# A change to a kernel

A Trainium2 kernel in raw Bass. Each change is traced through the code before it is run; then its result is given, and at the end why.

## The inputs

From the reference program:

~~~python
kernel_name = 'mk_macaron_d1_jaxref_r8_90f93d'
~~~

The reference program's inputs, by name, type and shape:

~~~text
L0_attn_input_sequence: float32 [4, 1024, 128]
L0_attn_Wk: float32 [128, 128]
L0_attn_bk: float32 [128]
L0_attn_gk: float32 [128]
L0_attn_betak: float32 [128]
L0_attn_Wq: float32 [128, 128]
L0_attn_bq: float32 [128]
L0_attn_gq: float32 [128]
L0_attn_betaq: float32 [128]
L0_attn_Wv: float32 [128, 128]
L0_attn_bv: float32 [128]
L0_attn_gv: float32 [128]
L0_attn_betav: float32 [128]
L0_ffn_wqkv: float32 [2, 128, 1536]
L0_ffn_q_scale: float32 [2, 64]
L0_ffn_k_scale: float32 [2, 64]
L0_ffn_wo: float32 [2, 512, 128]
L0_ffn_ln_g: float32 [2, 128]
L0_ffn_ln_b: float32 [2, 128]
L0_ffn_w1: float32 [2, 128, 682]
L0_ffn_b1: float32 [2, 682]
L0_ffn_w2: float32 [2, 341, 128]
L0_ffn_b2: float32 [2, 128]
~~~

## The kernel

This version passes the check below. Parts that the changes do not touch are left out, as marked.

~~~python
from contextlib import ExitStack
import numpy as np
import concourse.bass as bass
from concourse import mybir
ALU = mybir.AluOpType
ACT = mybir.ActivationFunctionType
AX = mybir.AxisListType.X
F32 = mybir.dt.float32
BF16 = mybir.dt.bfloat16
P = 128
DIM = 128
HEADS = 8
DH = 64
WIN = 64
INNER = HEADS * DH
HID = DIM * 4 * 2 // 3
DEPTH = 2
SEQS = 4
SLEN = 1024
TILES = SLEN // P
ITERS = DEPTH * SEQS
NT = ITERS * TILES
PAIRS = HEADS // 2
CH = [(0, 128), (128, 128), (256, HID - 256)]
EPS = 1e-5
QK_SCALE = float(DH) ** 0.5
HALF = TILES // 2
LOAD, TH, QKV, TQK, ATT, WO, FFN_IN = 0, 1, 2, 3, 4, 5, 6
BURST = TILES + FFN_IN - 1
LAST = (ITERS - 1) * TILES + BURST
class Tile:
    def __init__(self, it, c, stack):
        self.it, self.c = it, c
        self.i = c % TILES
        self.first = stack * NT
    def count(self, back=0, every=1, unit=1):
        c = self.c - back + self.first
        k = (c // every + 1) * unit
        return k if self.it is None else self.it * (TILES // every * unit) + k
    def loads(self):
        k = self.c // TILES
        layer = (k if self.it is None else self.it + k) // SEQS
        return layer + (self.first // NT * DEPTH + 1)
def need(eng, sem, count):
    if not isinstance(count, int) or count > 0:
        eng.wait_ge(sem, count)
def pipeline(eng, step, stack):
    def tile_of(it, g):
        def f(skew):
            c = g - skew
            if it is None and not 0 <= c < NT:
                return None
            return Tile(it, c, stack)
        return f
    def burst_of(it, g):
        if (g - BURST) % TILES or (it is None and g < BURST):
            return None
        n = (g - BURST) // TILES + stack * ITERS
        return n if it is None else it + n
    for g in range(TILES):
        step(tile_of(None, g), burst_of(None, g))
    with eng.Fori(1, ITERS) as it:
        for j in range(TILES):
            step(tile_of(it, j), burst_of(it, j))
    for g in range(NT, LAST + 1):
        step(tile_of(None, g), burst_of(None, g))
def build(nc, x_in, w_attn, b_attn, kq_gain, v_gain, wqkv, qk_gain, wo_in, ln_gb, w1_in, b1_in, w2_in,
          b2_in, rope_in, mask_in, ident_in, out):
    stream = nc.dram_tensor("stream", [DEPTH + 1, SEQS, SLEN + 1, DIM], F32, kind="Internal").ap()
    mid = nc.dram_tensor("mid", [SEQS, SLEN, DIM], F32, kind="Internal").ap()
    with ExitStack() as ctx:
        def sb(name, shape, dt=F32):
            return ctx.enter_context(nc.sbuf_tensor(name, shape, dt))
        def ps(name, cols):
            return ctx.enter_context(nc.psum_tensor(name, [P, cols], F32))
        def sem(name):
            return ctx.enter_context(nc.semaphore(name))
        def sems(name, n):
            return [sem(f"{name}{k}") for k in range(n)]
        ident = sb("ident", [P, P])
        ident_b = sb("ident_b", [P, P], BF16)
        mask_f = sb("mask_f", [P, 2, P])
        mask_b = sb("mask_b", [P, 2, P], BF16)
# ... lines 84 to 116 left out
        qgain = sb("qgain", [P, 2, HEADS])
        rope_c = sb("rope_c", [P, 2 * INNER])
        rope_s = sb("rope_s", [P, 2 * INNER])
        q_r = sb("q_r", [P, 2, INNER])
        k_a = sb("k_a", [P, INNER])
        k_r = sb("k_r", [P, 2, INNER])
        qT = sb("qT", [P, 2, PAIRS, P])
        kT = sb("kT", [P, 2, PAIRS, 2, P])
        v_own = sb("v_own", [P, 4, INNER])
        v_prev = sb("v_prev", [P, 4, INNER])
        top = sb("top", [P, 2, HEADS])
        shift = sb("shift", [P, 2, HEADS])
        probs = sb("probs", [P, 2, HEADS, P])
        psums = sb("psums", [P, 2, HEADS])
# ... lines 131 to 155 left out
        QK = ps("QK", 1024)
        VB = ps("VB", 512)
        SC = ps("SC", 1024)
        TT = ps("TT", 1024)
        OB = ps("OB", 512)
# ... lines 161 to 175 left out
        s_k = sem("s_k")
        s_v = sem("s_v")
        s_sq = sem("s_sq")
# ... lines 179 to 185 left out
        s_rot = sem("s_rot")
        s_qr = sem("s_qr")
        s_ka = sem("s_ka")
        s_kr = sem("s_kr")
        s_tqk = sem("s_tqk")
        s_qT = sem("s_qT")
        s_kT = sem("s_kT")
        s_s = sem("s_s")
        s_mx = sem("s_mx")
        s_sh = sem("s_sh")
        s_p = sem("s_p")
        s_tp = sem("s_tp")
# ... lines 198 to 200 left out
        s_rsum = sem("s_rsum")
# ... lines 202 to 208 left out
        s_st2 = sem("s_st2")
# ... lines 210 to 219 left out
        s_xn = sem("s_xn")
# ... lines 221 to 249 left out
        def banks(k):
            src = TT if k % 2 == 0 else QK
            return src[:, 0:512], src[:, 512:1024]
        def qk(ap):
            return ap.rearrange("p (t h d) -> p t h d", t=2, d=DH)
        def rows(ap):
            return ap.rearrange("(t p) c -> p t c", p=P)
        def stack_done(eng, stack):
            eng.wait_ge(s_st, (stack + 1) * ITERS * 32 + 16)
# ... lines 259 to 283 left out
            def load_rope(l, i):
                sp.dma_start(rope[:, i], rope_all[:, l, i]).then_inc(s_rope[i], 16)
            def load_ffn(l):
                sp.dma_start(w_1[:], w_1all[:, l]).then_inc(s_ffnw, 16)
                sp.dma_start(b_1[:], b_1all[:, l]).then_inc(s_ffnw, 16)
                sp.dma_start(b_2[:], b_2all[:, l]).then_inc(s_ffnw, 16)
                for c, (at, n) in enumerate(CH):
                    sp.dma_start(w_2[0:n, c, :], w2_in[l, at:at + n, :]).then_inc(s_ffnw, 16)
            def load_qkv(l):
                sp.dma_start(w_qkv[:], wqkv[l]).then_inc(s_qkvw, 16)
            def load_wo(l):
                sp.dma_start(w_o[:], wo_in[l].rearrange("(c p) n -> p c n", p=P)).then_inc(s_wow, 16)
            def loads(t, l, s):
                i, k = t.i, t.i % 4
                base = P * i
                sp.dma_start(x_att[:, i, :], stream[l, s, base + 1:base + 1 + P, :]).then_inc(s_x[i], 16)
                sp.dma_start(h[:, k, 0:64], stream[l, s, base + 1:base + 1 + P, 0:64]).then_inc(s_h[k], 16)
                sp.dma_start(h[:, k, 64:128], stream[l, s, base:base + P, 64:128]).then_inc(s_h[k], 16)
# ... lines 302 to 314 left out
            def store(l, s, n):
                for half in range(2):
                    need(sp, s_xn, n * 2 + (half + 1))
                    a, b = half * HALF, (half + 1) * HALF
                    sp.dma_start(rows(stream[l + 1, s, 1 + a * P:1 + b * P, :]), x_new[:, a:b, :]).then_inc(s_st, 16)
# ... lines 320 to 323 left out
                        def tile(skew):
                            n = j - skew + c
                            return Tile(it, n, k) if it is not None or 0 <= n < NT else None
# ... lines 327 to 339 left out
                def wait_tile(s_, n, unit=1):
                    need(sp, s_, (n + k * NT + 1) * unit)
# ... lines 342 to 350 left out
                def rope_after(i):
                    def do():
                        wait_tile(s_rot, m + i)
                        load_rope(1, i)
                    return do
                iteration(None, m, 0, SEQS - 1, 0, SEQS - 2,
                          [(i + 3, rope_after(i)) for i in range(TILES - 3)])
                def after_qkv():
                    wait_tile(s_v, m + TILES - 1)
                    load_qkv(1)
                def after_wo():
                    wait_tile(s_y, m + TILES - 1)
                    load_wo(1)
# ... lines 364 to 393 left out
        def _(pe):
            mm = nc.tensor.matmul
            def transpose(dst, src):
                return nc.tensor.transpose(dst, src, ident[:])
            pe.wait_ge(s_w, N_CONST)
# ... lines 399 to 402 left out
                        k = (l * 2 + g) * 3 + c
                        last = mm(VB[0:n, k:k + 1], w_1raw[:, l, g * HID + at:g * HID + at + n],
                                  ln_gb_sb[:, 1, l:l + 1], start=True, stop=True)
            last.then_inc(s_b1mm, 1)
            pe.wait_ge(s_b1, 1)
            def step(stack):
                def f(tile, burst):
                    if t := tile(QKV):
                        i, b = t.i, t.i % 2
                        if i == 0:
                            pe.wait_ge(s_qkvw, t.loads() * 16)
                        pe.wait_ge(s_hT, t.count())
                        need(pe, s_rot, t.count(back=1))
                        need(pe, s_sq, t.count(back=1))
                        for m, signal in ((0, s_q), (1, s_k)):
                            mm(QK[:, m * 512:m * 512 + 512], hT[:, b, :], w_qkv[:, m * 512:m * 512 + 512],
                               start=True, stop=True).then_inc(signal, 1)
                        if t2 := tile(FFN_IN + 1):
                            pe.wait_ge(s_h2T, t2.count())
                        mm(VB[:], hT[:, b, :], w_qkv[:, 1024:1536], start=True, stop=True).then_inc(s_v, 1)
                    if t := tile(WO):
                        if t.i == 0:
                            pe.wait_ge(s_wow, t.loads() * 16)
                        pe.wait_ge(s_oT, t.count())
                        for c in range(PAIRS):
                            last = mm(OB[:, 0:DIM], oT[:, c, :], w_o[:, c, :], start=(c == 0), stop=(c == PAIRS - 1))
                        last.then_inc(s_y, 1)
                    if t := tile(ATT):
                        b = t.i % 2
                        pe.wait_ge(s_p, t.count())
                        pe.wait_ge(s_qT, t.count())
                        pe.wait_ge(s_kT, t.count())
                        for hd in range(HEADS):
                            last = transpose(TT[:, hd * P:hd * P + P], probs[:, b, hd, :])
                        last.then_inc(s_tp, 1)
                    if t := tile(TH):
                        pe.wait_ge(s_h[t.i % 4], t.count(every=4, unit=32))
                        need(pe, s_vown, t.count(back=1))
                        need(pe, s_hT, t.count(back=1))
                        transpose(VB[:, 0:P], h[:, t.i % 4, :]).then_inc(s_th, 1)
                    if t := tile(FFN_IN):
                        pe.wait_ge(s_h2n, t.count())
                        if t2 := tile(QKV):
                            pe.wait_ge(s_vown, t2.count())
                        else:
                            pe.wait_ge(s_h2T, t.count(back=1))
                        transpose(VB[:, P:2 * P], h2n[:, t.i % 2, :]).then_inc(s_th2, 1)
                    if t := tile(ATT):
                        b = t.i % 2
                        pe.wait_ge(s_pTv, t.count())
                        pe.wait_ge(s_pTa, t.count())
                        need(pe, s_xm, t.count(back=1))
                        pe.wait_ge(s_vlo[b], t.count(every=2, unit=16))
                        if t.it is not None or t.c > 0:
                            pe.wait_ge(s_vup[1 - b], t.count(back=1, every=2, unit=16))
                        for w, v in ((0, v_prev), (1, v_own)):
                            for hd in range(HEADS):
                                last = mm(OB[64 * w:64 * w + 64, hd * DH:hd * DH + DH],
                                          pT[:, hd, 64 * w:64 * w + 64], v[:, t.i % 4, hd * DH:hd * DH + DH],
                                          start=True, stop=True)
                        last.then_inc(s_o, 1)
                    if t := tile(TQK):
                        b = t.i % 2
                        pe.wait_ge(s_qr, t.count())
                        pe.wait_ge(s_kr, t.count())
                        for m, src in ((0, q_r), (1, k_r)):
                            for c in range(PAIRS):
                                last = transpose(TT[:, m * 512 + c * P:m * 512 + c * P + P], src[:, b, c * P:c * P + P])
                        last.then_inc(s_tqk, 1)
                    if t := tile(ATT):
                        pe.wait_ge(s_on, t.count())
                        for c in range(PAIRS):
                            last = transpose(OB[:, c * P:c * P + P], o_n[:, c * P:c * P + P])
                        last.then_inc(s_to, 1)
                    if t := tile(TQK):
                        i, b = t.i, t.i % 2
                        need(pe, s_p, t.count(back=1))
                        m = 1 if i == 0 else 0
                        for bank in range(2):
                            mm(SC[:, bank * 512:bank * 512 + 512], ident_b[:],
                               mask_b[:, m:m + 1, :].to_broadcast([P, 4, P]), start=True, stop=False,
                               skip_group_check=True)
                        pe.wait_ge(s_qT, t.count())
                        pe.wait_ge(s_kT, t.count())
                        sc = SC[:, :].rearrange("q (c e b k) -> q c e b k", c=PAIRS, e=2, b=2)
                        for c in range(PAIRS):
                            last = mm(sc[:, c, :, 0, :], qT[:, b, c, :], kT[:, b, c, :, 0:64],
                                      start=False, stop=True, skip_group_check=True)
                        for c in range(PAIRS):
                            if i:
                                last = mm(sc[0:64, c, :, 1, :], qT[:, b, c, 0:64], kT[:, 1 - b, c, :, 64:128],
                                          start=False, stop=True, skip_group_check=True)
                        for c in range(PAIRS):
                            last = mm(sc[64:128, c, :, 1, :], qT[:, b, c, 64:128], kT[:, b, c, :, 64:128],
                                      start=False, stop=True, skip_group_check=True)
                        last.then_inc(s_s, 1)
                    if burst is not None:
                        ffn(tile, burst)
                return f
            def ffn(tile, n):
                last_in = tile(FFN_IN)
                pe.wait_ge(s_h2T, last_in.count())
                pe.wait_ge(s_ffnw, last_in.loads() * 96)
                if t := tile(QKV):
                    pe.wait_ge(s_rot, t.count())
                    pe.wait_ge(s_sq, t.count())
                if t := tile(TQK):
                    pe.wait_ge(s_kT, t.count())
                def w1_pair(k):
                    half, c = divmod(k, 3)
                    at, m = CH[c]
                    a, g = banks(k)
                    if k >= 2:
                        pe.wait_ge(s_act2, n * 6 + (k - 1))
                    rhs = h2T[:, half * 512:half * 512 + 512]
                    mm(g[0:m], w_1[:, HID + at:HID + at + m], rhs, start=True, stop=True)
                    mm(a[0:m], w_1[:, at:at + m], rhs, start=True, stop=True).then_inc(s_w1, 1)
                def w2_half(half):
                    dst = VB if half == 0 else OB
                    pe.wait_ge(s_act2, n * 6 + (3 * half + 3))
                    if half == 0:
                        if t := tile(TH):
                            pe.wait_ge(s_hT, t.count())
                    elif t := tile(ATT):
                        pe.wait_ge(s_oT, t.count())
                    for q in range(HALF):
                        for c, (at, m) in enumerate(CH):
                            last = mm(dst[:, q * DIM:q * DIM + DIM], act2[0:m, half, c, q * P:q * P + P],
                                      w_2[0:m, c, :], start=(c == 0), stop=(c == 2))
                    last.then_inc(s_w2, 1)
                for k in range(4):
                    w1_pair(k)
                w2_half(0)
                w1_pair(4)
                w1_pair(5)
                w2_half(1)
                pe.wait_ge(s_xn, n * 2 + 2)
            pipeline(pe, step(0), 0)
            stack_done(pe, 0)
            with pe.Fori(0, SEQS) as s:
                pe.wait_ge(g_y, s * 2 + (SEQS + 1))
                for i in range(TILES):
                    last = transpose(TT[:, i * P:i * P + P], x_new[:, i, :])
                last.then_inc(g_ty, 1)
                pe.wait_ge(g_yT, s + 1)
                for i in range(TILES):
                    if i >= 2:
                        pe.wait_ge(g_z, s * TILES + (i - 1))
                    mm(QK[:, i % 2 * 512:i % 2 * 512 + 384], h2T[:, i * P:i * P + P],
                       w_kqv[:, :, :].rearrange("p a b -> p (a b)"), start=True, stop=True).then_inc(g_pr, 1)
                zn = act2[:].rearrange("p a b c -> p (a b c)").rearrange("p (i m) -> p i m", i=TILES)
                pe.wait_ge(g_zn, s + 1)
# ... lines 555 to 591 left out
        def _(dve):
# ... lines 593 to 615 left out
            last.then_inc(s_b1, 1)
            def stats(src, n, slot0=0):
                for k in range(n):
                    last = v.bn_stats(st_g[:, slot0 + k, :], src(k))
                return last
            def stats_fence(n):
                dve.wait_ge(g_st, n * 2 - 1)
                v.tensor_copy(fence[:], zeros[:, 0:1]).then_inc(g_st, 1)
            def aggregate(n):
                for k in range(n):
                    last = v.bn_aggr(mv_g[:, k, :], st_g[:, k, :])
                return last
            def layer_norm(src, dst, n_st, n_rs):
                stats(lambda k: src[:, k, :], TILES).then_inc(g_st, 1)
                stats_fence(n_st)
                aggregate(TILES).then_inc(g_mv, 1)
                dve.wait_ge(g_rs, n_rs)
                for k in range(TILES):
                    last = v.tensor_scalar(dst[:, k, :], src[:, k, :], mv_g[:, k, 0:1], rs_g[:, k:k + 1],
                                           ALU.subtract, ALU.mult)
                return last
            for s in range(SEQS):
                dve.wait_ge(g_ld, 16 * (s + 1))
                need(dve, g_sto, 16 * s)
                layer_norm(x_att, x_new, s + 1, s + 1).then_inc(g_y, 1)
            def step(tile, burst):
                if t := tile(FFN_IN):
                    b, k = t.i % 2, t.i % 4
                    dve.wait_ge(s_h2[k], t.count(every=4, unit=48))
                    v.bn_stats(st2[:, b, :], h2[:, k, :]).then_inc(s_st2, 1)
                if t := tile(ATT):
                    b = t.i % 2
                    dve.wait_ge(s_s, t.count())
                    v.tensor_reduce(top[:, b, :], SC[:, :].rearrange("q (h k) -> q h k", h=HEADS), AX, ALU.max).then_inc(s_mx, 1)
                    dve.wait_ge(s_mx, t.count())
                    dve.wait_ge(s_qg, t.count())
                    if t2 := tile(FFN_IN):
                        dve.wait_ge(s_st2, t2.count())
                    v.scalar_tensor_tensor(out=shift[:, b, :], in0=top[:, b, :], scalar=-1.0, in1=qgain[:, b, :],
                                           op0=ALU.mult, op1=ALU.mult).then_inc(s_sh, 1)
                if t := tile(FFN_IN):
                    b = t.i % 2
                    if not tile(ATT):
                        dve.wait_ge(s_st2, t.count())
                    v.bn_aggr(mv2[:, b, :], st2[:, b, :]).then_inc(s_mv2, 1)
                if t := tile(QKV):
# ... lines 662 to 665 left out
                    for m, signal in ((0, s_q), (1, s_k)):
# ... lines 667 to 671 left out
                        for half in range(2):
                            a, o = 32 * half, 32 * (1 - half)
                            last = v.tensor_tensor(qk(rope_s[:])[:, m, :, a:a + 32], src[:, :, o:o + 32],
                                                   sin[:, :, a:a + 32].to_broadcast([P, HEADS, 32]), ALU.mult)
                    last.then_inc(s_rot, 1)
                if t := tile(FFN_IN):
                    b, k = t.i % 2, t.i % 4
                    dve.wait_ge(s_rs2, t.count())
                    need(dve, s_th2, t.count(back=2))
                    v.tensor_scalar(h2n[:, b, :], h2[:, k, :], mv2[:, b, 0:1], rstd2[:, b, :],
                                    ALU.subtract, ALU.mult).then_inc(s_h2n, 1)
                if t := tile(WO):
                    i, b = t.i, t.i % 2
                    dve.wait_ge(s_y, t.count())
                    dve.wait_ge(s_x[i], t.count(every=TILES, unit=16))
                    need(dve, s_xb2, t.count(back=2))
                    v.tensor_tensor(x_mid[:, i, :], OB[:, 0:DIM], x_att[:, i, :], ALU.add).then_inc(s_xm, 1)
                if t := tile(ATT):
                    dve.wait_ge(s_tp, t.count())
                    need(dve, s_o, t.count(back=1))
                    v.tensor_copy(pT[:, 0:4, :], TT[:, 0:512].rearrange("k (h q) -> k h q", h=4)).then_inc(s_pTv, 1)
                if t := tile(QKV):
                    b = t.i % 2
                    dve.wait_ge(s_sq, t.count())
                    need(dve, s_rn, t.count(back=2))
                    v.tensor_reduce(norm2[:, b, :], sq[:].rearrange("p (h d) -> p h d", d=DH), AX, ALU.add).then_inc(s_n2, 1)
                    dve.wait_ge(s_n2, t.count())
                    v.tensor_scalar(clip2[:, b, :], norm2[:, b, :], 1e-24, None, ALU.max).then_inc(s_cl, 1)
                if t := tile(ATT):
                    b = t.i % 2
                    v.reciprocal(rsums[:, b, :], psums[:, b, :]).then_inc(s_rsum, 1)
                    dve.wait_ge(s_rsum, t.count())
                    dve.wait_ge(s_o, t.count())
                    need(dve, s_to, t.count(back=1))
                    v.tensor_tensor(o_n[:].rearrange("q (h d) -> q h d", h=HEADS),
                                    OB[:, :].rearrange("q (h d) -> q h d", h=HEADS),
                                    rsums[:, b, :].unsqueeze(2).to_broadcast([P, HEADS, DH]), ALU.mult).then_inc(s_on, 1)
                if burst is not None:
                    n = burst
                    for k in range(6):
# ... lines 712 to 714 left out
                        v.scalar_tensor_tensor(out=act2[0:m, half, c, :], in0=banks(k)[0][0:m], scalar=b_1[0:m, c:c + 1],
                                               in1=gelu[0:m, k % 2, :], op0=ALU.add, op1=ALU.mult).then_inc(s_act2, 1)
                        if k == 3 or k == 5:
                            half = k // 4
                            dve.wait_ge(s_w2, n * 2 + (half + 1))
                            if half == 0:
                                dve.wait_ge(s_xb2, tile(FFN_IN).count())
                                dve.wait_ge(s_st, n * 32 + 16)
                            src = (VB if half == 0 else OB)[:, :].rearrange("p (t c) -> p t c", t=HALF)
                            v.tensor_tensor(x_new[:, half * HALF:half * HALF + HALF, :], src,
                                            x_b2[:, half * HALF:half * HALF + HALF, :], ALU.add).then_inc(s_xn, 1)
            pipeline(dve, step, 0)
            stack_done(dve, 0)
            with dve.Fori(0, SEQS) as s:
# ... lines 729 to 748 left out
                for i in range(TILES + 1):
# ... lines 750 to 755 left out
                    if i:
# ... lines 757 to 761 left out
                        v.tensor_copy((pT2 if b else pT)[:, 0:4, :],
                                      TT[:, 0:512].rearrange("k (h q) -> k h q", h=4)).then_inc(g_pTv, 1)
                        v.reciprocal(rl_g[:, b:b + 1], sm_g[:, b:b + 1]).then_inc(g_rl, 1)
                        dve.wait_ge(g_rl, s * TILES + (k + 1))
# ... lines 766 to 768 left out
                        v.scalar_tensor_tensor(out=x_2[:, k, :], in0=(OB if b else VB)[:, 0:DIM], scalar=rl_g[:, b:b + 1],
                                               in1=sq[:, k * DIM:k * DIM + DIM], op0=ALU.mult, op1=ALU.add).then_inc(g_x2, 1)
                dve.wait_ge(g_x2, s * TILES + TILES)
                layer_norm(x_2, x_new, s * 3 + (SEQS + 3), s * 3 + (SEQS + 3)).then_inc(g_y, 1)
            pipeline(dve, step, 1)
            for s in range(SEQS):
                dve.wait_ge(g_ld, SEQS * 16 + SEQS * 32 + (s + 1) * 32)
                dve.wait_ge(g_sto, (SEQS * 3 + s) * 16)
                v.scalar_tensor_tensor(out=x_new[:].rearrange("p t c -> p (t c)"), in0=x_b2[:].rearrange("p t c -> p (t c)"),
                                       scalar=0.5, in1=x_att[:].rearrange("p t c -> p (t c)"),
                                       op0=ALU.mult, op1=ALU.add).then_inc(g_x2, 1)
        @block.scalar
        def _(act):
            def copy(dst, src):
                return nc.scalar.activation(dst, src, ACT.Copy)
            def step(tile, burst):
                if t := tile(ATT):
                    b = t.i % 2
                    act.wait_ge(s_sh, t.count())
                    need(act, s_tp, t.count(back=2))
                    need(act, s_rsum, t.count(back=2))
                    for hd in range(HEADS):
                        last = nc.scalar.activation(probs[:, b, hd, :], SC[:, hd * P:hd * P + P], ACT.Exp,
                                                    bias=shift[:, b, hd:hd + 1], scale=qgain[:, b, hd:hd + 1],
                                                    accum_out=psums[:, b, hd:hd + 1])
                    last.then_inc(s_p, 1)
                if t := tile(QKV):
                    b = t.i % 2
                    act.wait_ge(s_v, t.count())
                    need(act, s_o, t.count(back=3))
                    if t.it is not None or t.c >= 2:
                        act.wait_ge(s_vlo[b], t.count(back=2, every=2, unit=16))
                        act.wait_ge(s_vup[b], t.count(back=2, every=2, unit=16))
                    copy(v_own[:, t.i % 4, :], VB[:]).then_inc(s_vown, 1)
                    act.wait_ge(s_k, t.count())
                    need(act, s_n2, t.count(back=1))
                    act.wait_ge(s_rot, t.count())
                    nc.scalar.activation(sq[:], QK[:], ACT.Square).then_inc(s_sq, 1)
                if t := tile(ATT):
                    act.wait_ge(s_tp, t.count())
                    need(act, s_o, t.count(back=1))
                    copy(pT[:, 4:8, :], TT[:, 512:1024].rearrange("k (h q) -> k h q", h=4)).then_inc(s_pTa, 1)
                if t := tile(TH):
                    act.wait_ge(s_th, t.count())
                    if t2 := tile(FFN_IN):
                        act.wait_ge(s_th2, t2.count())
                    need(act, s_v, t.count(back=2))
                    copy(hT[:, t.i % 2, :], VB[:, 0:P]).then_inc(s_hT, 1)
                if t := tile(FFN_IN):
                    act.wait_ge(s_th2, t.count())
                    copy(h2T[:, t.i * P:t.i * P + P], VB[:, P:2 * P]).then_inc(s_h2T, 1)
                if t := tile(TQK):
                    b = t.i % 2
                    act.wait_ge(s_tqk, t.count())
                    need(act, s_s, t.count(back=1))
                    copy(qT[:, b], TT[:, 0:512].rearrange("d (c t) -> d c t", c=PAIRS)).then_inc(s_qT, 1)
                    for e in range(2):
                        last = copy(kT[64 * e:64 * e + 64, b, :, e, :],
                                    TT[64 * e:64 * e + 64, 512:1024].rearrange("d (c t) -> d c t", c=PAIRS))
                    last.then_inc(s_kT, 1)
                if t := tile(ATT):
                    act.wait_ge(s_to, t.count())
                    need(act, s_y, t.count(back=1))
                    copy(oT[:], OB[:].rearrange("d (c t) -> d c t", c=PAIRS)).then_inc(s_oT, 1)
                if burst is not None:
                    n = burst
                    for k in range(6):
                        c = k % 3
                        m = CH[c][1]
                        act.wait_ge(s_w1, n * 6 + (k + 1))
                        if k >= 2:
                            act.wait_ge(s_act2, n * 6 + (k - 1))
                        nc.scalar.activation(gelu[0:m, k % 2, :], banks(k)[1][0:m], ACT.Gelu,
                                             bias=b_1[0:m, 3 + c:4 + c]).then_inc(s_gelu, 1)
            act.wait_ge(s_zero, ZEROED)
            pipeline(act, step, 0)
            stack_done(act, 0)
            with act.Fori(0, SEQS) as s:
                act.wait_ge(g_ty, s + 1)
                copy(h2T[:], TT[:]).then_inc(g_yT, 1)
                for m, src, dst in ((0, TT, rope_c), (1, SC, rope_s)):
                    act.wait_ge(g_tk, s * 2 + (m + 1))
                    nc.scalar.activation(dst[:], src[:], ACT.Identity, bias=kq_gb[:, 2 * m + 1:2 * m + 2],
                                         scale=kq_gb[:, 2 * m:2 * m + 1]).then_inc(g_kT, 1)
                for i in range(TILES + 1):
                    if i < TILES:
# ... lines 855 to 861 left out
                    if i:
# ... lines 863 to 867 left out
                        copy((pT2 if b else pT)[:, 4:8, :],
                             TT[:, 512:1024].rearrange("k (h q) -> k h q", h=4)).then_inc(g_pTa, 1)
            pipeline(act, step, 1)
        @block.gpsimd
        def _(pool):
            g = nc.gpsimd
            pool.wait_ge(s_w, N_CONST)
            for l in range(DEPTH):
                last = g.tensor_scalar(w_1all[:, l, :], w_1raw[:, l, :], ln_gb_sb[:, 0, l:l + 1], None, ALU.mult)
            last.then_inc(s_fold, 1)
            pool.wait_ge(s_zero, ZEROED)
            def rstd(n, mv_count, ve_count):
                need(pool, g_mv, mv_count)
                g.tensor_tensor(ve_g[:, 0:n], mv_g[:, 0:n, 1], epsilon[:, 0:n], ALU.add).then_inc(g_ve, 1)
                pool.wait_ge(g_ve, ve_count)
                g.tensor_tensor(rs_g[:, 0:n], ve_g[:, 0:n], mhalf[:, 0:n], ALU.pow).then_inc(g_rs, 1)
            for s in range(SEQS):
                rstd(TILES, s + 1, s + 1)
            def step(tile, burst):
                if t := tile(FFN_IN):
                    i, b = t.i, t.i % 2
                    if i == 0:
                        pool.wait_ge(s_ffnw, t.loads() * 96)
                        k = t.count(back=TILES, every=TILES, unit=2)
                        need(pool, s_xn, k)
                    pool.wait_ge(s_xm, t.count())
                    g.tensor_tensor(x_b2[:, i, :], x_mid[:, i, :], b_2[:], ALU.add).then_inc(s_xb2, 1)
                    need(pool, s_mv2, t.count())
                    g.tensor_tensor(ve2[:, b, :], mv2[:, b, 1:2], epsilon[:, 0:1], ALU.add).then_inc(s_ve2, 1)
                    pool.wait_ge(s_ve2, t.count())
                    g.tensor_tensor(rstd2[:, b, :], ve2[:, b, :], mhalf[:, 0:1], ALU.pow).then_inc(s_rs2, 1)
                if t := tile(QKV):
                    b = t.i % 2
                    pool.wait_ge(s_rot, t.count())
                    need(pool, s_tqk, t.count(back=2))
                    g.tensor_tensor(q_r[:, b, :], rope_c[:, 0:512], rope_s[:, 0:512], ALU.add).then_inc(s_qr, 1)
                    need(pool, s_kr, t.count(back=1))
                    g.tensor_tensor(k_a[:], rope_c[:, 512:1024], rope_s[:, 512:1024], ALU.add).then_inc(s_ka, 1)
                    pool.wait_ge(s_cl, t.count())
                    g.tensor_tensor(rnorm[:, b, :], clip2[:, b, :], mhalf[:, 0:16], ALU.pow).then_inc(s_rn, 1)
                    pool.wait_ge(s_rn, t.count())
                    pool.wait_ge(s_ka, t.count())
                    g.tensor_tensor(k_r[:, b, :].rearrange("p (h d) -> p h d", h=HEADS),
                                    k_a[:].rearrange("p (h d) -> p h d", h=HEADS),
                                    rnorm[:, b, 8:16].unsqueeze(2).to_broadcast([P, HEADS, DH]), ALU.mult).then_inc(s_kr, 1)
                    need(pool, s_p, t.count(back=2))
                    g.tensor_tensor(qgain[:, b, :], rnorm[:, b, 0:8], gain8[:], ALU.mult).then_inc(s_qg, 1)
            pipeline(pool, step, 0)
            stack_done(pool, 0)
            with pool.Fori(0, SEQS) as s:
                rstd(TILES, s * 3 + (SEQS + 1), s * 3 + (SEQS + 1))
                pool.wait_ge(g_y, s * 2 + (SEQS + 1))
                g.tensor_tensor(sq[:], x_mid[:].rearrange("p t c -> p (t c)"), x_new[:].rearrange("p t c -> p (t c)"),
                                ALU.add).then_inc(g_xy, 1)
                rstd(24, s * 3 + (SEQS + 2), s * 3 + (SEQS + 2))
                pool.wait_ge(g_zn, s + 1)
                z = act2[:].rearrange("p a b c -> p (a b c)").rearrange("p (i m) -> p i m", i=TILES)
                vz = z[:, :, 2 * DIM:3 * DIM]
                g.tensor_tensor(x_b2[:], vz, v_gb[:, 0:1, :].to_broadcast([P, TILES, DIM]), ALU.mult).then_inc(g_vg, 1)
                pool.wait_ge(g_vg, s * 2 + 1)
                g.tensor_tensor(v_g[:], x_b2[:], v_gb[:, 1:2, :].to_broadcast([P, TILES, DIM]), ALU.add).then_inc(g_vg, 1)
                rstd(TILES, s * 3 + (SEQS + 3), s * 3 + (SEQS + 3))
            pipeline(pool, step, 1)
ZEROED = 7
N_CONST = 15 * 16
# ... lines 933 to 940 left out
    scale = np.power(base[None, :], power[:, None]).astype(f)
    cos, sin = np.cos(ang), np.sin(ang)
    rope = np.zeros((SLEN, 2, 2, DH), f)
    for m, sc in ((0, scale), (1, f(1.0) / scale)):
# ... lines 945 to 957 left out
    return (np.ascontiguousarray(rope), np.ascontiguousarray(mask), np.eye(P, dtype=f))
def kernel(**inputs):
# ... lines 960 to 962 left out
    A, L = "L0_attn_", "L0_ffn_"
# ... lines 964 to 982 left out
    args = [nc.dram_tensor(k, v.shape, mybir.dt.from_np(v.dtype), kind="ExternalInput").ap() for k, v in arrays.items()]
    out = nc.dram_tensor("out", [SEQS, SLEN, DIM], F32, kind="ExternalOutput").ap()
# ... lines 985 to 988 left out
~~~

## The check

Each version is built for the chip and then run in the instruction-level simulator with its race detector on. The run must end, and the outputs must be finite and agree with the reference within bounds. A version can fail by a data race, a semaphore race, a deadlock, NaN or inf, wrong values, a read of memory that it has not written, or a refusal by the build. The simulator fills memory that was never written with NaN and refuses most reads of bytes that still belong to an earlier tile.

## Change 1, to the kernel above

~~~diff
--- before.py
+++ after.py
@@ -58,12 +58,12 @@
         n = (g - BURST) // TILES + stack * ITERS
         return n if it is None else it + n
     for g in range(TILES):
-        step(tile_of(None, g), burst_of(None, g))
+        step(tile_of(None, g), burst_of(None, g), None)
     with eng.Fori(1, ITERS) as it:
         for j in range(TILES):
-            step(tile_of(it, j), burst_of(it, j))
+            step(tile_of(it, j), burst_of(it, j), burst_of(it, j - 1))
     for g in range(NT, LAST + 1):
-        step(tile_of(None, g), burst_of(None, g))
+        step(tile_of(None, g), burst_of(None, g), burst_of(None, g - 1))
 def build(nc, x_in, w_attn, b_attn, kq_gain, v_gain, wqkv, qk_gain, wo_in, ln_gb, w1_in, b1_in, w2_in,
           b2_in, rope_in, mask_in, ident_in, out):
     stream = nc.dram_tensor("stream", [DEPTH + 1, SEQS, SLEN + 1, DIM], F32, kind="Internal").ap()
@@ -406,35 +406,41 @@
             last.then_inc(s_b1mm, 1)
             pe.wait_ge(s_b1, 1)
             def step(stack):
-                def f(tile, burst):
+                def f(tile, burst, before):
                     if t := tile(QKV):
                         i, b = t.i, t.i % 2
                         if i == 0:
                             pe.wait_ge(s_qkvw, t.loads() * 16)
                         pe.wait_ge(s_hT, t.count())
-                        need(pe, s_rot, t.count(back=1))
-                        need(pe, s_sq, t.count(back=1))
+                        if tile(TQK + 1):
+                            pe.wait_ge(s_kT, t.count(back=2))
+                        else:
+                            need(pe, s_rot, t.count(back=1))
+                            need(pe, s_sq, t.count(back=1))
                         for m, signal in ((0, s_q), (1, s_k)):
                             mm(QK[:, m * 512:m * 512 + 512], hT[:, b, :], w_qkv[:, m * 512:m * 512 + 512],
                                start=True, stop=True).then_inc(signal, 1)
                         if t2 := tile(FFN_IN + 1):
                             pe.wait_ge(s_h2T, t2.count())
+                        if before is not None:
+                            pe.wait_ge(s_xn, before * 2 + 1)
                         mm(VB[:], hT[:, b, :], w_qkv[:, 1024:1536], start=True, stop=True).then_inc(s_v, 1)
                     if t := tile(WO):
                         if t.i == 0:
                             pe.wait_ge(s_wow, t.loads() * 16)
                         pe.wait_ge(s_oT, t.count())
+                        if before is not None:
+                            pe.wait_ge(s_xn, before * 2 + 2)
                         for c in range(PAIRS):
                             last = mm(OB[:, 0:DIM], oT[:, c, :], w_o[:, c, :], start=(c == 0), stop=(c == PAIRS - 1))
                         last.then_inc(s_y, 1)
                     if t := tile(ATT):
                         b = t.i % 2
-                        pe.wait_ge(s_p, t.count())
-                        pe.wait_ge(s_qT, t.count())
-                        pe.wait_ge(s_kT, t.count())
-                        for hd in range(HEADS):
-                            last = transpose(TT[:, hd * P:hd * P + P], probs[:, b, hd, :])
-                        last.then_inc(s_tp, 1)
+                        for half in range(2):
+                            pe.wait_ge(s_p, t.count(unit=2) + (half - 1))
+                            for hd in range(4 * half, 4 * half + 4):
+                                last = transpose(TT[:, hd * P:hd * P + P], probs[:, b, hd, :])
+                            last.then_inc(s_tp, 1)
                     if t := tile(TH):
                         pe.wait_ge(s_h[t.i % 4], t.count(every=4, unit=32))
                         need(pe, s_vown, t.count(back=1))
@@ -447,6 +453,16 @@
                         else:
                             pe.wait_ge(s_h2T, t.count(back=1))
                         transpose(VB[:, P:2 * P], h2n[:, t.i % 2, :]).then_inc(s_th2, 1)
+                    if t := tile(TQK):
+                        b = t.i % 2
+                        pe.wait_ge(s_qr, t.count())
+                        pe.wait_ge(s_kr, t.count())
+                        if t2 := tile(QKV):
+                            pe.wait_ge(s_sq, t2.count())
+                        for m, src in ((0, q_r), (1, k_r)):
+                            for c in range(PAIRS):
+                                last = transpose(QK[:, m * 512 + c * P:m * 512 + c * P + P], src[:, b, c * P:c * P + P])
+                            last.then_inc(s_tqk, 1)
                     if t := tile(ATT):
                         b = t.i % 2
                         pe.wait_ge(s_pTv, t.count())
@@ -462,13 +478,12 @@
                                           start=True, stop=True)
                         last.then_inc(s_o, 1)
                     if t := tile(TQK):
-                        b = t.i % 2
-                        pe.wait_ge(s_qr, t.count())
-                        pe.wait_ge(s_kr, t.count())
-                        for m, src in ((0, q_r), (1, k_r)):
-                            for c in range(PAIRS):
-                                last = transpose(TT[:, m * 512 + c * P:m * 512 + c * P + P], src[:, b, c * P:c * P + P])
-                        last.then_inc(s_tqk, 1)
+                        need(pe, s_p, t.count(back=1, unit=2))
+                        m = 1 if t.i == 0 else 0
+                        for bank in range(2):
+                            mm(SC[:, bank * 512:bank * 512 + 512], ident_b[:],
+                               mask_b[:, m:m + 1, :].to_broadcast([P, 4, P]), start=True, stop=False,
+                               skip_group_check=True)
                     if t := tile(ATT):
                         pe.wait_ge(s_on, t.count())
                         for c in range(PAIRS):
@@ -476,26 +491,21 @@
                         last.then_inc(s_to, 1)
                     if t := tile(TQK):
                         i, b = t.i, t.i % 2
-                        need(pe, s_p, t.count(back=1))
-                        m = 1 if i == 0 else 0
-                        for bank in range(2):
-                            mm(SC[:, bank * 512:bank * 512 + 512], ident_b[:],
-                               mask_b[:, m:m + 1, :].to_broadcast([P, 4, P]), start=True, stop=False,
-                               skip_group_check=True)
-                        pe.wait_ge(s_qT, t.count())
                         pe.wait_ge(s_kT, t.count())
                         sc = SC[:, :].rearrange("q (c e b k) -> q c e b k", c=PAIRS, e=2, b=2)
-                        for c in range(PAIRS):
-                            last = mm(sc[:, c, :, 0, :], qT[:, b, c, :], kT[:, b, c, :, 0:64],
-                                      start=False, stop=True, skip_group_check=True)
-                        for c in range(PAIRS):
-                            if i:
-                                last = mm(sc[0:64, c, :, 1, :], qT[:, b, c, 0:64], kT[:, 1 - b, c, :, 64:128],
+                        for half in range(2):
+                            chunks = (2 * half, 2 * half + 1)
+                            for c in chunks:
+                                last = mm(sc[:, c, :, 0, :], qT[:, b, c, :], kT[:, b, c, :, 0:64],
                                           start=False, stop=True, skip_group_check=True)
-                        for c in range(PAIRS):
-                            last = mm(sc[64:128, c, :, 1, :], qT[:, b, c, 64:128], kT[:, b, c, :, 64:128],
-                                      start=False, stop=True, skip_group_check=True)
-                        last.then_inc(s_s, 1)
+                            for c in chunks:
+                                if i:
+                                    last = mm(sc[0:64, c, :, 1, :], qT[:, b, c, 0:64], kT[:, 1 - b, c, :, 64:128],
+                                              start=False, stop=True, skip_group_check=True)
+                            for c in chunks:
+                                last = mm(sc[64:128, c, :, 1, :], qT[:, b, c, 64:128], kT[:, b, c, :, 64:128],
+                                          start=False, stop=True, skip_group_check=True)
+                            last.then_inc(s_s, 1)
                     if burst is not None:
                         ffn(tile, burst)
                 return f
@@ -503,11 +513,6 @@
                 last_in = tile(FFN_IN)
                 pe.wait_ge(s_h2T, last_in.count())
                 pe.wait_ge(s_ffnw, last_in.loads() * 96)
-                if t := tile(QKV):
-                    pe.wait_ge(s_rot, t.count())
-                    pe.wait_ge(s_sq, t.count())
-                if t := tile(TQK):
-                    pe.wait_ge(s_kT, t.count())
                 def w1_pair(k):
                     half, c = divmod(k, 3)
                     at, m = CH[c]
@@ -536,7 +541,6 @@
                 w1_pair(4)
                 w1_pair(5)
                 w2_half(1)
-                pe.wait_ge(s_xn, n * 2 + 2)
             pipeline(pe, step(0), 0)
             stack_done(pe, 0)
             with pe.Fori(0, SEQS) as s:
@@ -638,21 +642,25 @@
                 dve.wait_ge(g_ld, 16 * (s + 1))
                 need(dve, g_sto, 16 * s)
                 layer_norm(x_att, x_new, s + 1, s + 1).then_inc(g_y, 1)
-            def step(tile, burst):
+            def step(tile, burst, before):
                 if t := tile(FFN_IN):
                     b, k = t.i % 2, t.i % 4
                     dve.wait_ge(s_h2[k], t.count(every=4, unit=48))
                     v.bn_stats(st2[:, b, :], h2[:, k, :]).then_inc(s_st2, 1)
                 if t := tile(ATT):
                     b = t.i % 2
-                    dve.wait_ge(s_s, t.count())
-                    v.tensor_reduce(top[:, b, :], SC[:, :].rearrange("q (h k) -> q h k", h=HEADS), AX, ALU.max).then_inc(s_mx, 1)
-                    dve.wait_ge(s_mx, t.count())
+                    need(dve, s_p, t.count(back=2, unit=2))
                     dve.wait_ge(s_qg, t.count())
-                    if t2 := tile(FFN_IN):
-                        dve.wait_ge(s_st2, t2.count())
-                    v.scalar_tensor_tensor(out=shift[:, b, :], in0=top[:, b, :], scalar=-1.0, in1=qgain[:, b, :],
-                                           op0=ALU.mult, op1=ALU.mult).then_inc(s_sh, 1)
+                    for half in range(2):
+                        hd = slice(4 * half, 4 * half + 4)
+                        dve.wait_ge(s_s, t.count(unit=2) + (half - 1))
+                        v.tensor_reduce(top[:, b, hd], SC[:, half * 512:half * 512 + 512].rearrange(
+                            "q (h k) -> q h k", h=4), AX, ALU.max).then_inc(s_mx, 1)
+                        if t2 := tile(FFN_IN):
+                            dve.wait_ge(s_st2, t2.count())
+                        dve.wait_ge(s_mx, t.count(unit=2) + (half - 1))
+                        v.scalar_tensor_tensor(out=shift[:, b, hd], in0=top[:, b, hd], scalar=-1.0, in1=qgain[:, b, hd],
+                                               op0=ALU.mult, op1=ALU.mult).then_inc(s_sh, 1)
                 if t := tile(FFN_IN):
                     b = t.i % 2
                     if not tile(ATT):
@@ -687,7 +695,7 @@
                     need(dve, s_xb2, t.count(back=2))
                     v.tensor_tensor(x_mid[:, i, :], OB[:, 0:DIM], x_att[:, i, :], ALU.add).then_inc(s_xm, 1)
                 if t := tile(ATT):
-                    dve.wait_ge(s_tp, t.count())
+                    dve.wait_ge(s_tp, t.count(unit=2) - 1)
                     need(dve, s_o, t.count(back=1))
                     v.tensor_copy(pT[:, 0:4, :], TT[:, 0:512].rearrange("k (h q) -> k h q", h=4)).then_inc(s_pTv, 1)
                 if t := tile(QKV):
@@ -699,6 +707,7 @@
                     v.tensor_scalar(clip2[:, b, :], norm2[:, b, :], 1e-24, None, ALU.max).then_inc(s_cl, 1)
                 if t := tile(ATT):
                     b = t.i % 2
+                    dve.wait_ge(s_p, t.count(unit=2))
                     v.reciprocal(rsums[:, b, :], psums[:, b, :]).then_inc(s_rsum, 1)
                     dve.wait_ge(s_rsum, t.count())
                     dve.wait_ge(s_o, t.count())
@@ -781,17 +790,18 @@
         def _(act):
             def copy(dst, src):
                 return nc.scalar.activation(dst, src, ACT.Copy)
-            def step(tile, burst):
+            def step(tile, burst, before):
                 if t := tile(ATT):
                     b = t.i % 2
-                    act.wait_ge(s_sh, t.count())
-                    need(act, s_tp, t.count(back=2))
+                    need(act, s_tp, t.count(back=2, unit=2))
                     need(act, s_rsum, t.count(back=2))
-                    for hd in range(HEADS):
-                        last = nc.scalar.activation(probs[:, b, hd, :], SC[:, hd * P:hd * P + P], ACT.Exp,
-                                                    bias=shift[:, b, hd:hd + 1], scale=qgain[:, b, hd:hd + 1],
-                                                    accum_out=psums[:, b, hd:hd + 1])
-                    last.then_inc(s_p, 1)
+                    for half in range(2):
+                        act.wait_ge(s_sh, t.count(unit=2) + (half - 1))
+                        for hd in range(4 * half, 4 * half + 4):
+                            last = nc.scalar.activation(probs[:, b, hd, :], SC[:, hd * P:hd * P + P], ACT.Exp,
+                                                        bias=shift[:, b, hd:hd + 1], scale=qgain[:, b, hd:hd + 1],
+                                                        accum_out=psums[:, b, hd:hd + 1])
+                        last.then_inc(s_p, 1)
                 if t := tile(QKV):
                     b = t.i % 2
                     act.wait_ge(s_v, t.count())
@@ -800,12 +810,11 @@
                         act.wait_ge(s_vlo[b], t.count(back=2, every=2, unit=16))
                         act.wait_ge(s_vup[b], t.count(back=2, every=2, unit=16))
                     copy(v_own[:, t.i % 4, :], VB[:]).then_inc(s_vown, 1)
-                    act.wait_ge(s_k, t.count())
                     need(act, s_n2, t.count(back=1))
                     act.wait_ge(s_rot, t.count())
                     nc.scalar.activation(sq[:], QK[:], ACT.Square).then_inc(s_sq, 1)
                 if t := tile(ATT):
-                    act.wait_ge(s_tp, t.count())
+                    act.wait_ge(s_tp, t.count(unit=2))
                     need(act, s_o, t.count(back=1))
                     copy(pT[:, 4:8, :], TT[:, 512:1024].rearrange("k (h q) -> k h q", h=4)).then_inc(s_pTa, 1)
                 if t := tile(TH):
@@ -819,12 +828,13 @@
                     copy(h2T[:, t.i * P:t.i * P + P], VB[:, P:2 * P]).then_inc(s_h2T, 1)
                 if t := tile(TQK):
                     b = t.i % 2
-                    act.wait_ge(s_tqk, t.count())
-                    need(act, s_s, t.count(back=1))
-                    copy(qT[:, b], TT[:, 0:512].rearrange("d (c t) -> d c t", c=PAIRS)).then_inc(s_qT, 1)
+                    act.wait_ge(s_tqk, t.count(unit=2) - 1)
+                    need(act, s_s, t.count(back=1, unit=2))
+                    copy(qT[:, b], QK[:, 0:512].rearrange("d (c t) -> d c t", c=PAIRS)).then_inc(s_qT, 1)
+                    act.wait_ge(s_tqk, t.count(unit=2))
                     for e in range(2):
                         last = copy(kT[64 * e:64 * e + 64, b, :, e, :],
-                                    TT[64 * e:64 * e + 64, 512:1024].rearrange("d (c t) -> d c t", c=PAIRS))
+                                    QK[64 * e:64 * e + 64, 512:1024].rearrange("d (c t) -> d c t", c=PAIRS))
                     last.then_inc(s_kT, 1)
                 if t := tile(ATT):
                     act.wait_ge(s_to, t.count())
@@ -883,7 +893,7 @@
                 g.tensor_tensor(rs_g[:, 0:n], ve_g[:, 0:n], mhalf[:, 0:n], ALU.pow).then_inc(g_rs, 1)
             for s in range(SEQS):
                 rstd(TILES, s + 1, s + 1)
-            def step(tile, burst):
+            def step(tile, burst, before):
                 if t := tile(FFN_IN):
                     i, b = t.i, t.i % 2
                     if i == 0:
@@ -899,7 +909,7 @@
                 if t := tile(QKV):
                     b = t.i % 2
                     pool.wait_ge(s_rot, t.count())
-                    need(pool, s_tqk, t.count(back=2))
+                    need(pool, s_tqk, t.count(back=2, unit=2))
                     g.tensor_tensor(q_r[:, b, :], rope_c[:, 0:512], rope_s[:, 0:512], ALU.add).then_inc(s_qr, 1)
                     need(pool, s_kr, t.count(back=1))
                     g.tensor_tensor(k_a[:], rope_c[:, 512:1024], rope_s[:, 512:1024], ALU.add).then_inc(s_ka, 1)
@@ -910,7 +920,7 @@
                     g.tensor_tensor(k_r[:, b, :].rearrange("p (h d) -> p h d", h=HEADS),
                                     k_a[:].rearrange("p (h d) -> p h d", h=HEADS),
                                     rnorm[:, b, 8:16].unsqueeze(2).to_broadcast([P, HEADS, DH]), ALU.mult).then_inc(s_kr, 1)
-                    need(pool, s_p, t.count(back=2))
+                    need(pool, s_p, t.count(back=2, unit=2))
                     g.tensor_tensor(qgain[:, b, :], rnorm[:, b, 0:8], gain8[:], ALU.mult).then_inc(s_qg, 1)
             pipeline(pool, step, 0)
             stack_done(pool, 0)
~~~

### Trace

1. Hunks in order.
 - `pipeline`: passes a third argument, `None` in the prologue, else `burst_of(it, j - 1)` or `burst_of(None, g - 1)`.
 - PE QKV: wait `s_kT` back=2 if `tile(TQK + 1)`, else the old `s_rot`/`s_sq`; new `s_xn` waits before VB and before OB.
 - PE ATT: probs transposes in two halves, `s_tp` and `s_p` twice per tile, `s_qT`/`s_kT` waits gone.
 - PE TQK: q/k transposes go into QK, earlier, `s_tqk` twice; the mask matmuls move before the `o_n` transposes; scores in halves, `s_s` twice.
 - `ffn`: start waits on `s_rot`, `s_sq`, `s_kT` and end wait on `s_xn` removed.
 - DVE: halves on `s_s`, `s_mx`, `s_sh`; `s_p` waits added. ACT: halves; `s_k` wait dropped; qT/kT read from QK. Pool: unit=2 on `s_tqk`, `s_p`.

2. Burst arithmetic. BURST = 8+6-1 = 13. `burst_of` is non-None when g ≡ 5 mod 8, from 13 in the unrolled part. In the loop, j=5 with it=1 gives n=(5-13)//8+1=0. `before` at j=6 is 0, the same burst. At j=0, `burst_of(it,-1)`: (-14)%8=2, None. LAST = 56+13 = 69; g=69 is burst 7, the final step, so no later step consumes `before` for it. g=64..69: g-1=68 gives 55%8=7, None. In the prologue g=0..7 there is no earlier burst. The values are right.

3. Does every engine's `step` take the third argument? PE `f(tile, burst, before)`, DVE, ACT and Pool `step(tile, burst, before)` all do. Sync has its own loop with `tile(skew)`, not `pipeline`.

4. QK WAR in the QKV step. Skews: QKV=2, TQK=3, so `tile(TQK + 1)` is tile g-4, and `t.count(back=2)` from c=g-2 is also g-4. At step g the last QK use was the TQK transposes of tile g-4 in step g-1, read by ACT's qT and kT copies; `s_kT` after both copies on in-order ACT covers them. At g=2,3 `tile(4)` is None: for g=3, `s_rot`/`s_sq` of tile 0 are awaited, and step 2 has no TQK. For g=2, `need` with count 0 skips. In the loop `tile(4)` is always a Tile, even j=0, it=1: c=-4, absolute tile 4. For stack 1, g=2: `s_rot` count with first=64 gives 64, satisfied.

5. Could the burst leave QK unread at the next QKV? `w1_pair` of k=1,3,5 writes QK. DVE and ACT read them; the next step's QKV q/k matmuls need `s_act2` for k=5. `w2_half(1)` waits `s_act2` n*6+6, and that is on PE before the next step. Likewise k=4 in TT. DVE's k=5 reads `banks(5)[0]`, ACT reads bank [1] before gelu, which precedes `s_act2`. Closed.

6. Burst start: `w1_pair(1)` writes QK without waits on `s_rot`, `s_sq`, `s_kT`. At the burst step, TQK (tile g-3) ran: PE waits `s_kT` of that tile before the scores, so QK copies are done. QKV's `s_sq` of g-2 was awaited before the transposes when both exist. At g=69, TQK tile 66 is absent; previous waits suffice. `w1_pair(0)` writes TT, last written by probs transposes of ATT tile; PE waited `s_pTv` and `s_pTa` in that step. With no ATT (g=69: 65 ≥ 64), the previous ones serve.

7. QK overwritten by transposes: readers of the q/k projections are DVE rope (`s_rot`) and ACT Square (`s_sq`). PE waits `s_sq` of `t2`=tile(QKV), and Square itself waits `s_rot`, so one wait covers both. But the rope parts at lines 667-671 also write `rope_c`, reading `src`; `s_rot` is on the last DVE op of the queue, in order. When QKV is absent (g=66): tile 63 TQK; its `s_sq` was awaited in which step? Step 65 had QKV tile 63. `s_sq` of 63 is not awaited at g=66 explicitly. `s_kr` of tile 63 is awaited: Pool `k_r` needs `s_rn`, from `s_cl`, from DVE `s_n2`, from `dve.wait_ge(s_sq)`. So ordered. `s_qr` gives `s_rot`.

8. Deadlock question: the step-g transposes (tile g-3) now wait for Square of tile g-2, step g. Square on ACT comes after the ATT Exp of tile g-4, `s_v` of tile g-2 and `s_vown`, `s_n2` back=1 and `s_rot` g-2. `s_v` is issued earlier on PE in step g. `s_n2` back=1 is DVE's previous step. `s_rot` g-2 on DVE comes after ATT's reduce (`s_s` of tile g-4, PE step g-1) and `bn_aggr`. Fine. PE before these transposes: `s_p` needs Exp, needing `s_sh`; `s_hT`, `s_vown`, `s_h2n`. TH on PE waits `s_vown` back=1 from c=g: tile g-1, hmm: TH=1, so c=g-1 and back=1 is g-2, this step's copy, as before.

9. ACT order: Exp, v_own, Square, pT upper, hT, h2T, qT/kT, oT. qT waits `s_tqk` half 1: PE transposes come after th2 and before the P·V matmuls, which wait `s_pTa`, `s_pTv`. The PE transposes need Square, earlier on ACT. PE FFN_IN waits `s_h2n` (DVE after rope) and `s_vown`. No cycle. ACT's hT needs `s_th`, `s_th2`, both before TQK on PE. DVE: h2n, WO add (`s_y`, PE early), pT, `norm2` (`s_sq`), reciprocal, `o_n` (`s_o`). `s_o` matmuls wait `s_xm` back=1 from ATT c=g-4, so tile g-5 = WO; earlier on DVE. Fine.

10. Step 8 at PE's VB: `s_xn` before*2+1, increment by DVE at k==3 of the previous burst: DVE waits `s_w2` n*2+1, issued by PE, plus `s_xb2` and `s_st`. PE's VB wait is in the next step's QKV, before anything DVE needs for the burst. For `s_xn` +2 before WO: needs `w2_half(1)`, earlier. At loop j=6 both tiles exist. In the epilogue no `before` is non-None.

11. But does anything else write VB or OB between the burst and those waits? Next-step order: QKV q/k to QK, VB (guarded), WO OB (guarded), all else later on PE. `w2_half(1)` writes OB after the wait on `s_oT` of ATT; `w2_half(0)` on `s_hT` of TH. VB's `h2T` columns: `s_h2T` of `last_in` awaited. Unchanged. At the final burst of the stack, PE goes to `stack_done`: `s_st` (stack+1)*8*32+16; the store waits `s_xn`, so VB/OB reads finished before the global section.

12. `s_xn` wait also guarded x_new? No, PE does not write it. h2T WAR: `h2T` columns rewritten by ACT in the next step after `s_th2`, which PE issues after the burst's w1 matmuls in order; matmuls complete in program order per the Trainium skill's TensorE page.

13. SC. Mask matmuls for tile g-3 wait `s_p` back=1 unit=2: c=g-3, tile g-4, count (g-4+1)*2, both Exp halves. DVE reduce of g-4 precedes via `s_sh`. At g=3, count 0 skips. In the loop `count` = it*16 + k with `TILES // every * unit`=16: correct. `need` with back in loop is an expression.

14. SC bits: `start=True` per bank, then partial writes `start=False`; no other TensorE write between them touches SC. Halves: `sc` is "q (c e b k)", c of 4, each c 256 columns; chunks 0,1 fill 512 columns = bank 0, and heads 0..3. So half 0's reader (DVE, bank 0) and PE writing bank 1 do not share a bank. `i == 0`: the last matmul is still the third group; heads h = c*2+e consistent with transposes of 128 columns per c. ACT Exp heads 0-3 in bank 0 while DVE reduces bank 1: disjoint.

15. Collision within halves: Exp half 0 needs `s_sh` first count (t.count(unit=2)-1), after the reduce of bank 0. TT halves: PE transposes heads 0-3 to TT[0:512], DVE reads bank 0 after `s_tp`-1, PE writes bank 1. ACT reads bank 1 after `s_tp` full. Good.

16. QK halves: transposes m=0 in bank 0, m=1 in bank 1; ACT reads qT bank 0 after 2n-1 while PE writes bank 1. kT after 2n. Partition 64 read start legal, same as before.

17. TT WAR: next ATT transposes at step g+1 overwrite TT; pT reads awaited through `s_pTv`/`s_pTa` in step g. After a burst, TT last used by k=4; guarded in step 5. Previously `s_qT`,`s_kT` protected TT from the old q/k usage, now gone. Good.

18. kT and qT WAR: ACT waits `s_s` back=1 unit=2 before writing qT[b], kT[b]; buffer b last read by tile t-2 and, as `kT[:, 1 - b]`, by tile t-1: `s_s` of t-1 covers.

19. DVE: `top`/`shift` WAR: shift[b] read by Exp of t-2, `s_p` back=2. psums read after `s_p` full by the reciprocal: previously implied by `s_tp`; now explicit. bn_aggr's `s_st2` wait remains inside the loop. probs WAR: `s_tp` back=2 unit=2. qgain read by Exp t-2: Pool `s_p` back=2 unit=2; DVE's shift reading qgain precedes Exp.

20. ACT Square dropped `s_k`: `s_rot` at DVE follows its waits on `signal` in `for m, signal in ((0, s_q), (1, s_k))`; the wait lines 667 region are left out. Rope reads QK m=1, so it must have waited `s_k`; transitive through `s_rot`.

21. Remaining consumers of `s_tp`, `s_s`, `s_p`, `s_mx`, `s_sh`, `s_tqk` in left-out parts: Sync's `iteration`, partly hidden lines 302-350, may wait on some; printed Sync waits name `s_rot`, `s_v`, `s_y`, `s_xn`. A smaller old count would matter only if Sync used them, and loads of x, h, rope and v moves have no need for them. The rope reload after `s_rot` is unaffected.

22. Pool `q_r` WAR: written for tile g-2 after `s_tqk` back=2 unit=2, both halves; k_r[b] write follows on Pool in order. Square of g-2 before step-g transposes waits on Pool through `s_n2` via DVE and, through `s_sh` and `s_rot`, on `s_qg` of g-4; `s_rot` rewrite of rope_c waits in left-out lines 662-665, probably on `s_qr`/`s_ka` back=1. Pool's `s_ka` of g-3 needs `s_kr` of g-4, which needs only step g-2 results. No cycle.

23. Stack boundary: stack 1 PE `TQK + 1` None at g=2,3; QK last used in the global section on PE. Its readers, ACT/DVE, finish before the global output that precedes stack 1's h loads awaited through `s_h`; unchanged by the diff. Semaphore counts with first=64: unit=2 gives (c+64+1)*2, matching 128 increments from stack 0.

24. Forecast. The riskiest access is the q/k transposes overwriting the QK projections; `pe.wait_ge(s_sq, t2.count())`, with Square behind `s_rot`, closes it. No printed line leaves a failure, so a pass is expected; hidden Sync waits are the residual doubt.

Verdict before the run: it passes the check (chance of passing: 86 in 100).

### Result

The version passed the check.

## Why change 1 passed

A near version failed with a data race:

~~~text
RaceCondition: Single-core race (core 0)
READ(psums) without proper synchronization with prior op WRITE(psums) which is Activation instruction #1108, but this READ is only synchronized with Activation instructions through #1107.
Prior Instruction I-7707 : ACT Activation wait:S[s_sh]>=126 out=[dt.float32@probs_set+512:[[2048, 128], [1, 128]], dt.float32@psums_set+4:[[16, 128], [1, 1]]] in=[dt.float32@SC_set+512:[[1024, 128], [1, 128]], dt.float32@shift_set+4:[[16, 128], [1, 1]], dt.float32@qgain_set+4:[[16, 128], [1, 1]], 0] func=ActivationFunctionType.Exp 
[cut]
~~~

From that version to this one:

~~~diff
--- before.py
+++ after.py
@@ -708,4 +708,5 @@
                 if t := tile(ATT):
                     b = t.i % 2
+                    dve.wait_ge(s_p, t.count(unit=2))
                     v.reciprocal(rsums[:, b, :], psums[:, b, :]).then_inc(s_rsum, 1)
                     dve.wait_ge(s_rsum, t.count())
~~~

The change splits the Exp pass, so one `s_tp` increment no longer covers all eight heads. DVE's `pT` copy now waits `t.count(unit=2) - 1`, and PE issued that half after `s_p` at the same odd count, which covers heads 0 to 3 only. `v.reciprocal(rsums[:, b, :], psums[:, b, :])` reads all eight sums. The full `s_tp` wait used to cover them; now `dve.wait_ge(s_p, t.count(unit=2))` does.

The near version lacks that line. Its message names an Exp writing `psums_set+4`, head 4 of buffer 0, after `s_sh` reaches 126: 2 × (62 + 1), so half 1 of tile 62. The READ is synchronized only through #1107, likely head 3's Exp.

Tile 62's ATT runs at g = 66, the first step with ATT but no QKV (66 − 2 = 64 = NT). In earlier steps DVE's `s_sq` wait stands before the reciprocal, and Square follows Exp on ScalarE, a strict FIFO by the Trainium skill's PSUM page. That explains why the report comes there and not at an earlier tile.

The rule comes from the message: a read needs an ordering with its last writer.

The trace in hindsight. The forecast was right. Step 19 decided it: "psums read after `s_p` full by the reciprocal: previously implied by `s_tp`; now explicit". The near version's failure confirms it. The step did not recount why the new odd `s_tp` count stops at head 3, nor that `s_sq` masks the gap while QKV runs. Step 24 put the greatest risk at the QK transposes; no run shown tests removing that wait.

One clause of step 10 has its order reversed: PE's VB wait comes after the burst matmuls that DVE needs, not "before anything DVE needs for the burst"; its finding that there is no deadlock stands. Steps 20, 21 and 22 rested on left-out lines (the rope waits, Sync's loop, "probably on `s_qr`/`s_ka`"), and step 23 on the global section, which is only partly printed. The pass settles those doubts for the simulator; it settles nothing about the chip.

To carry over. When one completion signal is split into halves, list every reader that relied on the whole count, including reads of side outputs such as `accum_out`, and check each in drain steps where waits under other stage guards are absent.
